# A change to a kernel

A Trainium2 kernel in raw Bass. Each change is traced through the code before it is run; then its result is given, and at the end why.

## The inputs

The reference program's inputs, by name, type and shape:

~~~text
L0_attn_hidden_states: float32 [16, 512, 128]
L0_attn_Wq: float32 [128, 128]
L0_attn_bq: float32 [128]
L0_attn_Wk: float32 [128, 128]
L0_attn_bk: float32 [128]
L0_attn_Wv: float32 [128, 128]
L0_attn_bv: float32 [128]
L0_attn_Wo: float32 [128, 128]
L0_attn_bo: float32 [128]
L0_attn_rel_bias: float32 [32, 16]
L0_ffn_W1: float32 [8, 128, 512]
L0_ffn_b1: float32 [8, 512]
L0_ffn_W2: float32 [8, 512, 128]
L0_ffn_b2: float32 [8, 128]
L0_ffn_Wg: float32 [128, 8]
L0_ffn_bg: float32 [8]
~~~

## The kernel

This version passes the check below. Parts that the changes do not touch are left out, as marked.

~~~python
from contextlib import ExitStack
import numpy as np
import concourse.bass as bass
from concourse import mybir
from concourse.alu_op_type import AluOpType as ALU
F32 = mybir.dt.float32
BF16 = mybir.dt.bfloat16
F16 = mybir.dt.float16
I32 = mybir.dt.int32
U32 = mybir.dt.uint32
ACT = mybir.ActivationFunctionType
AXX = mybir.AxisListType.X
P = 128
S = 512
D = 128
H = 16
HD = D // H
T = S // P
BUCKETS = 32
FAR = 59
HALF = 64
NPARTS = 3
STACK = NPARTS * NPARTS * HD
STEPS = (S // HALF - 1) * NPARTS
ROWS1 = STACK + STEPS
ROWS2 = ROWS1 + NPARTS
UH = 8
BW = 2 * HALF - 6
B1W = P + HALF
FWD = 192
BIAS_SCALE = 16.0
LOW_SCALE = 2048.0
LEAD = 12
EPS = 1e-5
RSQRT_SEED = 1597463007.0
NEWTON = 3
LN_STEPS = 4 + 4 * NEWTON
E = 8
TOPK = 2
DFF = 512
FT = DFF // P
TILE = 2 * P
TJ = TILE // P
ROW = D + 4
ID_COL, W_COL = D, D + 1
C_IDS = 0
C_IOTA8 = C_IDS + T
C_SIGN = C_IOTA8 + E
C_BASE = C_SIGN + E
C_PADID = C_BASE + E
C_IOTA = C_PADID + TJ
DEEP = 4
class Seq:
    def __init__(self, i, p):
        self.i, self.p, self.b = i, p, 2 * i + p
    def next(self, k):
        return Seq(self.i + (self.p + k) // 2, (self.p + k) % 2)
    @property
    def known(self):
        return isinstance(self.b, int)
def layer(nc, ctx, nb, io, out):
    sb = lambda name, shape, dt: ctx.enter_context(nc.sbuf_tensor(name, shape, dt))
    pb = lambda name, shape, dt: ctx.enter_context(nc.psum_tensor(name, shape, dt))
    sem = lambda name: ctx.enter_context(nc.semaphore(name))
    dram = lambda name, shape, dt: nc.dram_tensor(name, shape, dt, kind="Internal").ap()
# ... lines 66 to 70 left out
    wq = sb("wq", [P, D], F32)
    wk = sb("wk", [P, D], F32)
    wv = sb("wv", [P, D], F32)
    wo = sb("wo", [P, D], F32)
    bq = sb("bq", [P, 1], F32)
    bqs = sb("bqs", [P, 1], F32)
    bk = sb("bk", [P, 1], F32)
# ... lines 78 to 83 left out
    qst = [stacks[0:ROWS2, n, 0] for n in range(4)]
    kst = [stacks[0:ROWS2, n, 1] for n in range(4)]
# ... lines 86 to 97 left out
    qparts = sb("qparts", [P, NPARTS, S], BF16)
    kparts = sb("kparts", [P, NPARTS, S], BF16)
# ... lines 100 to 106 left out
        for name, shape in (("stats", [P, T, 6]), ("mv", [P, T, 2]), ("ln_a", [P, T]), ("ln_y", [P, T]), ("ln_t", [P, T])))
# ... lines 108 to 117 left out
    order = sb("order", [P, 2, P], BF16)
    rows = sb("rows", [P, T, TOPK, ROW], F32)
    padrows = sb("padrows", [P, TJ, ROW], F32)
    rowst = sb("rowst", [P, S], F32)
    logits = sb("logits", [P, T, E], F32)
    top = sb("top", [P, T, E], F32)
    topi = sb("topi", [P, T, E], U32)
    choice = sb("choice", [P, T, TOPK], F32)
    chosen = sb("chosen", [P, T * TOPK, E], F32)
    picked = sb("picked", [P, T * TOPK, E], F32)
    chosenb = sb("chosenb", [P, T, E], BF16)
    gate_d = sb("gate_d", [P, T], F32)
    gate_e = sb("gate_e", [P, T], F32)
    gate_s = sb("gate_s", [P, T], F32)
    token_base = sb("token_base", [P, 1], F32)
    counts = sb("counts", [P, E], F32)
    place = sb("place", [P, T, E], F32)
    slot_f = sb("slot_f", [P, T * TOPK], F32)
    slot_i = sb("slot_i", [P, T * TOPK], U32)
    b1col = sb("b1col", [P, E * DFF // P], F32)
# ... lines 138 to 145 left out
    tab_gelu = q32[:, 2 * ntiles:3 * ntiles]
    tab_silu = k32[:, 0:ntiles]
    tab_half = k32[:, ntiles:2 * ntiles]
    tab_pad = k32[:, 2 * ntiles:2 * ntiles + E].bitcast(I32)
    s1p = [pb(f"s1p{n}", [P, S], F32) for n in range(2)]
    s2p = [pb(f"s2p{n}", [P, 2, S], F32) for n in range(2)]
    pvp = pb("pvp", [P, S], F32)
    misc = pb("misc", [P, S], F32)
    bias_scr = dram("bias_scr", (H, S), F32)
    qk_scr = [dram(f"qk_scr{n}", (2, NPARTS, P, S), BF16) for n in range(2)]
    ctx_scr = [dram(f"ctx_scr{n}", (4, P, S), F32) for n in range(2)]
    m_scr = [dram(f"m_scr{n}", (NPARTS, UH * T, P), BF16) for n in range(2)]
    disp = dram("disp", (E * region + TILE, ROW), F32)
    b_scr = dram("b_scr", (NPARTS, E * DFF + E * D), BF16)
    rden_scr = [dram(f"rden_scr{n}", (P, S // HD), F32) for n in range(2)]
    flat0 = pt[0][:].rearrange("p a t s -> p (a t s)")
    bias_rows = pt[1][0:H, 0, 0, :]
    toep2 = flat0[:, 0:H * BW].rearrange("p (h w) -> p h w", h=H)
    at = H * BW
# ... lines 165 to 175 left out
    before = cut(0, 1024, ntiles * E).rearrange("p (n e) -> p n e", e=E)
# ... lines 177 to 204 left out
    band1_set = sem("band1_set")
# ... lines 206 to 211 left out
    steps_out = [sem(f"steps_out{n}") for n in range(2)]
    static_in = [sem(f"static_in{n}") for n in range(2)]
# ... lines 214 to 224 left out
    qk_out = [sem(f"qk_out{n}") for n in range(2)]
    stack_in = [sem(f"stack_in{n}") for n in range(4)]
# ... lines 227 to 250 left out
    chosen_set = sem("chosen_set")
# ... lines 252 to 278 left out
    dummy_out = sem("dummy_out")
    dispatch_started = sem("dispatch_started")
    stats_seen = sem("stats_seen")
    logits_seen = sem("logits_seen")
    split_started = sem("split_started")
    add_started = sem("add_started")
    apply_started = sem("apply_started")
    double_started = sem("double_started")
    LAST = nb - 1
    PROLOGUE = ["xt0", "q0", "k0", "v0", "xt1", "q1", "k1", "bias", "m0"]
    SLOT = ["gate", "rank", "m_mid", "v", "xt", "q", "k", "out", "m_end", "rowst"]
    TAIL = ["gate_a", "rank_a", "out", "rowst", "gate_b", "rank_b"]
    def slot_jobs(b):
        jobs = list(SLOT)
        if b == 0:
            jobs = [j for j in jobs if j not in ("out", "rowst")]
        if b < 2:
            jobs = [j for j in jobs if j not in ("gate", "rank")]
        if b + 2 > LAST:
            jobs = [j for j in jobs if j not in ("xt", "q", "k")]
        if b == LAST:
            jobs = [j for j in jobs if j not in ("v", "m_end")]
        return jobs
    def misc_count(seq, job):
        if not seq.known:
            return len(PROLOGUE) + len(slot_jobs(0)) + len(slot_jobs(1)) + len(SLOT) * (seq.b - 2) + SLOT.index(job) + 1
        before = len(PROLOGUE) + sum(len(slot_jobs(b)) for b in range(min(seq.b, nb)))
        return before + (TAIL if seq.b > LAST else slot_jobs(seq.b)).index(job) + 1
    def out_count(seq):
        return misc_count(seq.next(1), "out")
    def head_no(seq, h):
        return H * seq.b + h
    def slots(emit, eng):
        emit(Seq(0, 0))
        emit(Seq(0, 1))
        if nb > 4:
            with eng.Fori(1, nb // 2 - 1) as i:
                emit(Seq(i, 0))
                emit(Seq(i, 1))
        emit(Seq(nb // 2 - 1, 0))
        emit(Seq(nb // 2 - 1, 1))
    def ahead(seq, h):
        g = h + LEAD
        s = seq.next(g // H)
        return None if s.known and s.b > LAST else (s, g % H)
    def unit_buf(seq, h):
        return 2 * seq.p + h // UH
    def unit_no(seq, h):
        return 2 * seq.b + h // UH
    turns = ntiles // DEEP
    def tile_loop(emit, eng):
        emit(0)
        with eng.Fori(1, turns - 1) as m:
            emit(m)
        emit(turns - 1)
    def at_least(eng, sem_, value, from_):
        if not isinstance(from_, int) or from_ >= 0:
            eng.wait_ge(sem_, value)
    by_tile = lambda ap: ap.rearrange("(j p) r -> p j r", p=P)
    def experts_loads(sp):
# ... lines 339 to 341 left out
        for e in range(E):
            row = sp.value_load(tab_pad[0:1, e:e + 1], min_val=0, max_val=E * region)
            sp.dma_start(by_tile(disp[bass.ds(row, TILE)]), padrows[:]).then_inc(padded, 16)
        sp.wait_ge(brow_in, 32)
        sp.wait_ge(w_in, 32)
# ... lines 347 to 349 left out
        def load_tile(n, k):
            row = sp.value_load(tab_row[0:1, bass.ds(n, 1)], min_val=0, max_val=E * region)
            at_least(sp, xgt_full, n - DEEP + 1, n - DEEP)
            at_least(sp, meta_set, n - DEEP + 1, n - DEEP)
            sp.dma_start(xg[k], by_tile(disp[bass.ds(row, TILE)])).then_inc(xg_in[k], 16)
        def load_w1(n, k):
            off = sp.value_load(tab_off[0:1, bass.ds(n, 1)], min_val=0, max_val=(E - 1) * DFF)
            at_least(sp, h_full, n - DEEP + 1, n - DEEP)
            sp.dma_start(w1t[k], w1[:, bass.ds(off, DFF)]).then_inc(w1_in[k], 16)
            sp.dma_start(b1t[k], b1rows[:, bass.ds(off, DFF)]).then_inc(w1_in[k], 16)
# ... lines 360 to 363 left out
        def turn(m):
            for k in range(DEEP):
                n = DEEP * m + k
                left = ntiles - n if isinstance(n, int) else DEEP
                if left > DEEP or not isinstance(n, int):
                    load_tile(n + DEEP, k)
                if left > 3:
                    load_w1(n + 3, (k + 3) % DEEP)
# ... lines 372 to 378 left out
        def transpose_rows(n, k, m):
            pe.wait_ge(xg_in[k], 16 * (m + 1))
            at_least(pe, xgt_set, n - 1, n - 2)
            for j in range(TJ):
                mm = nc.tensor.transpose(xgtp[k % 2][:, P * j:P * j + P], xg[k][:, j, 0:D], ident[:])
            mm.then_inc(xgt_full, 1)
        def hidden(n, k, m):
            pe.wait_ge(w1_in[k], 32 * (m + 1))
            pe.wait_ge(xgt_set, n + 1)
            at_least(pe, silu_set, n - 1, n - 2)
            for f in range(FT):
                nc.tensor.matmul(hp[k % 2][:, f, :], w1t[k][:, P * f:P * f + P], xgt[k % 2], start=True, stop=False)
                mm = nc.tensor.matmul(hp[k % 2][:, f, :], b1t[k][:, P * f:P * f + P], ones3[:], start=False, stop=True)
            mm.then_inc(h_full, 1)
        def back(n, k):
            off = pe.value_load(tab_off[0:1, bass.ds(n, 1)], min_val=0, max_val=(E - 1) * DFF)
            pe.wait_ge(acts_set, n + 1)
            at_least(pe, y_set, n - 1, n - 2)
            for j in range(TJ):
                for f in range(FT):
                    nc.tensor.matmul(yp[k % 2][:, j, :], acts[k % 2][:, f, P * j:P * j + P], w2[:, bass.ds(off + P * f, D)],
                                     start=(f == 0), stop=False)
                mm = nc.tensor.matmul(yp[k % 2][:, j, :], ones3[:, 0:P], b2rows[:, bass.ds(off, D)], start=False, stop=True)
            mm.then_inc(y_full, 1)
# ... lines 403 to 407 left out
        def turn(m):
            for k in range(DEEP):
                n = DEEP * m + k
                left = ntiles - n if isinstance(n, int) else DEEP
                if left > 3:
                    transpose_rows(n + 3, (k + 3) % DEEP, m + (k + 3) // DEEP)
                if left > 2:
                    hidden(n + 2, (k + 2) % DEEP, m + (k + 2) // DEEP)
                back(n, k)
        tile_loop(turn, pe)
    def experts_functions(act):
        act.wait_ge(tables_set, 1)
        def copy_rows(n, k):
            act.wait_ge(xgt_full, n + 1)
            at_least(act, h_full, n - 1, n - 2)
            nc.scalar.copy(xgt[k % 2], xgtp[k % 2]).then_inc(xgt_set, 1)
        def functions(n, k):
            act.wait_ge(h_full, n + 1)
            at_least(act, acts_set, n - 1, n - 2)
            nc.scalar.activation(gelu[k % 2], hp[k % 2], ACT.Gelu, scale=tab_gelu[:, bass.ds(n, 1)])
            nc.scalar.activation(tanh[k % 2], hp[k % 2], ACT.Tanh, scale=tab_half[:, bass.ds(n, 1)]).then_inc(functions_set, 1)
        for n in range(2):
            copy_rows(n, n)
# ... lines 431 to 433 left out
        def turn(m):
            for k in range(DEEP):
                n = DEEP * m + k
                left = ntiles - n if isinstance(n, int) else DEEP
                if left > 3:
                    copy_rows(n + 3, (k + 3) % DEEP)
                if left > 2:
                    functions(n + 2, (k + 2) % DEEP)
        tile_loop(turn, act)
    def chain_on(eng, sem_, before, alone=None):
        done = [0]
        def link(ins):
            done[0] += 1
            ins.then_inc(sem_, 1)
            wait = eng.wait_ge(sem_, before + done[0])
            return wait.then_inc(alone, 1) if alone else wait
        return link
    def inverse_root(eng, n, chain, seq):
        link = chain_on(eng, chain, LN_STEPS * seq.b + 2, apply_started)
        a, y, yy = ln_a[n], ln_y[n], ln_t[n]
        link(eng.tensor_scalar(a[:], mv[n][:, :, 1], EPS, None, ALU.add))
        link(eng.tensor_scalar(y[:].bitcast(I32), a[:].bitcast(I32), -0.5, RSQRT_SEED, ALU.mult, ALU.add))
        for _ in range(NEWTON):
            link(eng.tensor_tensor(yy[:], y[:], y[:], ALU.mult))
            link(eng.tensor_tensor(yy[:], yy[:], a[:], ALU.mult))
            link(eng.tensor_scalar(yy[:], yy[:], -0.5, 1.5, ALU.mult, ALU.add))
            link(eng.tensor_tensor(y[:], yy[:], y[:], ALU.mult))
    def ln1_apply(eng, seq):
        eng.wait_ge(ln_chain, LN_STEPS * seq.b + 2).then_inc(apply_started, 1)
        inverse_root(eng, 0, ln_chain, seq)
        if not (seq.known and seq.b == 0):
            before = seq.next(-1)
            count = 1 if before.known and before.b == 0 else (
                5 if before.known and before.b == 1 else misc_count(before.next(-2), "xt"))
            eng.wait_ge(misc_full, count).then_inc(apply_started, 1)
        for t in range(T):
            ins = eng.tensor_scalar(xn[:, t, :], xin[seq.p][:, t, :], mv[0][:, t, 0:1], ln_y[0][:, t:t + 1],
                                    ALU.subtract, ALU.mult)
        ins.then_inc(xn_set, 1)
    def ln2_apply(eng, seq):
# ... lines 474 to 481 left out
        eng.tensor_scalar(rows[:, :, :, ID_COL], numbers[:, C_IDS:C_IDS + T].rearrange("p (t o) -> p t o", o=1).to_broadcast((P, T, TOPK)),
                          token_base[:], None, ALU.add).then_inc(rows_set, 1)
        eng.wait_ge(rows_set, seq.b + 1).then_inc(apply_started, 1)
        eng.tensor_scalar(token_base[:], token_base[:], float(S), None, ALU.add).then_inc(base_set, 1)
    def normalise(eng, seq):
        eng.wait_ge(norm_in, 32 * (seq.b + 1))
        eng.tensor_tensor(ctxt[:], ctxt[:], rdenb[:], ALU.mult).then_inc(ctxt_set, 1)
    def split(eng, seq, k, count, src, parts):
        eng.wait_ge(misc_free, count)
        if not (seq.known and seq.b == 0):
            eng.wait_ge(qk_out[k], 16 * seq.b).then_inc(split_started, 1)
        base = 6 * seq.b + 3 * k
        eng.tensor_copy(parts[:, 0, :], src[:]).then_inc(parts_chain, 1)
        eng.wait_ge(parts_chain, base + 1)
        eng.tensor_tensor(rest[:], src[:], parts[:, 0, :], ALU.subtract).then_inc(parts_chain, 1)
        eng.wait_ge(parts_chain, base + 2).then_inc(split_started, 1)
        eng.tensor_copy(parts[:, 1, :], rest[:]).then_inc(parts_chain, 1)
        eng.wait_ge(parts_chain, base + 3)
        eng.tensor_tensor(parts[:, 2, :], rest[:], parts[:, 1, :], ALU.subtract).then_inc(qk_parts, 1)
    def experts_vectors(dve):
# ... lines 502 to 527 left out
        link(nc.vector.tensor_tensor(tab_t, tab_t, before[:, :, E - 1], ALU.mult))
        nc.vector.tensor_tensor(tab_row, tab_r, tab_t, ALU.add).then_inc(tables_set, 1)
        def take_numbers(n, k, m):
            dve.wait_ge(xg_in[k], 16 * (m + 1))
            at_least(dve, y_out, 32 * (n - DEEP + 1), n - DEEP)
            nc.vector.tensor_copy(ids[k], xg[k][:, :, ID_COL])
            nc.vector.tensor_copy(wts[k], xg[k][:, :, W_COL]).then_inc(meta_set, 1)
        def activations(n, k):
            dve.wait_ge(functions_set, n + 1)
            nc.vector.scalar_tensor_tensor(tanh[k % 2], tanh[k % 2], tab_silu[:, bass.ds(n, 1)], hp[k % 2], ALU.add, ALU.mult).then_inc(silu_set, 1)
            dve.wait_ge(silu_set, n + 1)
            at_least(dve, y_full, n - 1, n - 2)
            nc.vector.scalar_tensor_tensor(acts[k % 2], tanh[k % 2], 0.5, gelu[k % 2], ALU.mult, ALU.add).then_inc(acts_set, 1)
        def weigh(n, k):
            dve.wait_ge(y_full, n + 1)
            at_least(dve, y_out, 32 * (n - 1), n - 2)
            for j in range(TJ):
                ins = nc.vector.tensor_scalar(yw[k % 2][:, j, :], yp[k % 2][:, j, :], wts[k][:, j:j + 1], None, ALU.mult)
            ins.then_inc(y_set, 1)
# ... lines 547 to 550 left out
        def turn(m):
            for k in range(DEEP):
                n = DEEP * m + k
                left = ntiles - n if isinstance(n, int) else DEEP
                if left > 1:
                    activations(n + 1, (k + 1) % DEEP)
                weigh(n, k)
                if left > 2:
                    take_numbers(n + 2, (k + 2) % DEEP, m + (k + 2) // DEEP)
        tile_loop(turn, dve)
    def experts_scatters(pool):
        pool.wait_ge(x2_out, 16 * nb)
        pool.wait_ge(dummy_out, 16)
        def turn(m):
            for k in range(DEEP):
                n = DEEP * m + k
                at_least(pool, y_out, 32 * n, n - 1)
                pool.wait_ge(y_set, n + 1).then_inc(add_started, 1)
                for j in range(TJ):
                    pool.indirect_dma_start(out, bass.IndirectOffsetOnAxis(ids[k][:, j:j + 1], 0), yw[k % 2][:, j, :], None, compute_op=ALU.add).then_inc(y_out, 16)
        tile_loop(turn, pool)
    block = ctx.enter_context(nc.Block())
    @block.sync
    def _(sp):
        for dst, src in ((rel[:], io["rel"]), (onehot, io["onehot"]), (stepmask, io["stepmask"])):
            sp.dma_start(dst, src).then_inc(bias_consts_in, 16)
        def load_x(seq):
            if not (seq.known and seq.b < 2):
                sp.wait_ge(xn_set, seq.b - 1)
            sp.dma_start(xin[seq.p][:], io["x"][bass.ds(seq.b, 1)].rearrange("o (t p) d -> p (o t) d", p=P)).then_inc(x_in[seq.p], 16)
        def store_parts(seq):
            sp.wait_ge(qk_parts, 2 * seq.b + 1)
            sp.dma_start(qk_scr[seq.p][0].rearrange("i p s -> p i s"), qparts[:]).then_inc(qk_out[0], 16)
            sp.wait_ge(qk_parts, 2 * seq.b + 2)
            sp.dma_start(qk_scr[seq.p][1].rearrange("i p s -> p i s"), kparts[:]).then_inc(qk_out[1], 16)
        def load_stack(seq, half):
            buf = 2 * seq.p + half
            if not (seq.known and seq.b < 2):
                sp.wait_ge(s2_full, 2 * (H * (seq.b - 2) + UH * (half + 1)))
            for k in range(2):
                sp.wait_ge(qk_out[k], 16 * (seq.b + 1))
            for i in range(NPARTS):
                for j in range(NPARTS):
                    r = HD * (NPARTS * i + j)
                    for dst, which, part in ((qst, 0, i), (kst, 1, j)):
                        src = qk_scr[seq.p][which, part].rearrange("(h d) s -> d h s", d=HD)
                        sp.dma_start(dst[buf][r:r + HD], src[:, UH * half:UH * half + UH, :]).then_inc(stack_in[buf], 16)
        def store_ctx(seq, g):
            sp.wait_ge(ctx_copied, 4 * seq.b + g + 1)
            sp.dma_start(ctx_scr[seq.p][g], ctxu[g % 2][:]).then_inc(ctx_out[g % 2], 16)
        load_x(Seq(0, 0))
        load_x(Seq(0, 1))
        static_rows = io["kstatic"].rearrange("r (o s) -> r o s", o=1).to_broadcast((ROWS2 - STACK, UH, S))
        sp.wait_ge(dummy_set, 1)
        sp.dma_start(by_tile(out[tokens:]), padrows[:, :, 0:D]).then_inc(dummy_out, 16)
        for dst, src in ((ident[:], io["ident"]), (wq[:], io["wq"]), (wk[:], io["wk"]),
                         (bq[:], io["bq"].rearrange("(p o) -> p o", o=1)), (bk[:], io["bk"].rearrange("(p o) -> p o", o=1))):
            sp.dma_start(dst, src).then_inc(proj_in, 16)
        sp.wait_ge(bias_sb, 1)
        sp.dma_start(bias_scr, bias_rows).then_inc(bias_out, 16)
        for dst, src in ((wv[:], io["wv"]), (bv[:], io["bv"].rearrange("(p o) -> p o", o=1)),
                         (pick[:], io["pick"].rearrange("k p n -> p k n")), (numbers[:], io["numbers"])):
            sp.dma_start(dst, src).then_inc(consts_in, 16)
        sp.wait_ge(bias_out, 16)
        sp.dma_start(toep1, bass.AP(bias_scr.tensor, FWD, [[1, P], [S, H], [1, B1W]])).then_inc(toep_in, 16)
        for lo in (0, HALF):
            sp.dma_start(toep2[lo:lo + HALF], bass.AP(bias_scr.tensor, 0, [[1, HALF], [S, H], [1, BW]])).then_inc(toep_in, 16)
        for half in range(2):
            sp.wait_ge(steps_set, half + 1)
            for buf in (half, half + 2):
                sp.dma_start(qst[buf][STACK:ROWS1], steprows).then_inc(steps_out[half], 16)
            if half == 0:
                sp.dma_start(kst[0][STACK:ROWS2], static_rows).then_inc(static_in[0], 16)
                store_parts(Seq(0, 0))
                load_stack(Seq(0, 0), 0)
        for buf in range(1, 4):
            sp.dma_start(kst[buf][STACK:ROWS2], static_rows).then_inc(static_in[1], 16)
        load_stack(Seq(0, 0), 1)
        for dst, src in ((wg[:], io["wg"]), (order[:], io["order"]), (wo[:], io["wo"]),
                         (bg[:], io["bg"].rearrange("(o e) -> o e", o=1).to_broadcast((P, E))),
                         (bo[:], io["bo"].rearrange("(o d) -> o d", o=1).to_broadcast((P, D)))):
            sp.dma_start(dst, src).then_inc(late_consts_in, 16)
        sp.wait_ge(pads_set, 1)
        sp.dma_start(by_tile(disp[E * region:]), padrows[:]).then_inc(padded, 16)
# ... lines 635 to 642 left out
        def slot(seq):
# ... lines 644 to 649 left out
            if not first:
                if not (seq.known and seq.b == 1):
                    sp.wait_ge(misc_free, out_count(seq.next(-2)))
                sp.dma_start(xres[:], io["x"][bass.ds(prev.b, 1)].rearrange("o (t p) d -> p (o t) d", p=P)).then_inc(xres_in, 16)
                store_ctx(prev, 2)
            if not last:
# ... lines 656 to 667 left out
        def finish_ctx(seq):
            store_ctx(seq, 3)
            sp.wait_ge(ctx_out[0], 32 * (seq.b + 1))
            sp.wait_ge(ctx_out[1], 32 * (seq.b + 1))
            heads = ctx_scr[seq.p].rearrange("g (c r) s -> (g c) r s", r=32)
            sp.dma_start(den[:], heads[:, HD, :].rearrange("h (j n) -> h j n", j=HD)).then_inc(den_in, 16)
            sp.dma_start(ctxt[:], heads[:, 0:HD, :]).then_inc(norm_in, 16)
            sp.wait_ge(rden_set, seq.b + 1)
            sp.dma_start(rden_scr[seq.p], rden[:]).then_inc(rden_out, 16)
            sp.wait_ge(rden_out, 16 * (seq.b + 1))
            sp.dma_start(rdenb[:], rden_scr[seq.p].rearrange("(h o j) n -> h o (j n)", j=HD, o=1).to_broadcast((H, HD, S))).then_inc(norm_in, 16)
        def store_x2(seq):
            sp.wait_ge(misc_free, out_count(seq))
            sp.dma_start(out[0:tokens].rearrange("(b t p) d -> b p t d", p=P, t=T)[bass.ds(seq.b, 1)].rearrange("o p t d -> p (o t) d"),
                         x2[:]).then_inc(x2_out, 16)
        def load_expert_weights():
            sp.wait_ge(s2_full, 2 * H * LAST)
            sp.wait_ge(bcol_out, 32)
            sp.wait_ge(pv_done, 4 * T * LAST)
            sp.dma_start(b1rows, b_scr[:, 0:E * DFF]).then_inc(brow_in, 16)
            sp.dma_start(w1.rearrange("d (e f) -> d e f", e=E), io["w1"].rearrange("e d f -> d e f")).then_inc(w_in, 16)
            sp.dma_start(w2.rearrange("f (e d) -> f e d", d=D), io["w2"].rearrange("e (t f) d -> f (e t) d", f=P)).then_inc(w_in, 16)
# ... lines 690 to 699 left out
    def _(pe):
        filled = [0]
        def open_misc(count):
            if not (isinstance(count, int) and count == 1):
                pe.wait_ge(misc_free, count - 1)
        def job_xt(seq, count):
            open_misc(count)
            pe.wait_ge(xn_set, seq.b + 1)
            for t in range(T):
                mm = nc.tensor.transpose(misc[:, P * t:P * t + P], xn[:, t, :], ident[:])
            mm.then_inc(misc_full, 1)
        def job_project(seq, count, w, xt_count):
            open_misc(count)
            pe.wait_ge(misc_free, xt_count)
            nc.tensor.matmul(misc[:], w[:], xnt[seq.p][:], start=True, stop=True).then_inc(misc_full, 1)
        def job_v(seq, count):
            open_misc(count)
            for t in range(T):
                mm = nc.tensor.matmul(misc[:, D * t:D * t + D], xnt[seq.p][:, P * t:P * t + P], wv[:], start=True, stop=True)
            mm.then_inc(misc_full, 1)
        def job_m(seq, half, count):
            open_misc(count)
            pe.wait_ge(s1_free, 4 * (head_no(seq, UH * half) + UH))
            nc.tensor.transpose(misc[0:UH * T, 0:P], negm[half][:], ident[:]).then_inc(misc_full, 1)
        def job_out(seq, count):
            open_misc(count)
            pe.wait_ge(ctxt_set, seq.b + 1)
            for t in range(T):
                mm = nc.tensor.matmul(misc[:, D * t:D * t + D], ctxt[:, P * t:P * t + P], wo[:], start=True, stop=True)
            mm.then_inc(misc_full, 1)
        def job_rowst(seq, count):
            open_misc(count)
            pe.wait_ge(rows_set, seq.b + 1)
            for t in range(T):
                mm = nc.tensor.transpose(misc[:, P * t:P * t + P], rows[:, t, 0, 0:D], ident[:])
            mm.then_inc(misc_full, 1)
        def job_gate(seq, count):
            open_misc(count)
            for t in range(T):
                mm = nc.tensor.matmul(misc[:, E * t:E * t + E], rowst[:, P * t:P * t + P], wg[:], start=True, stop=True)
            mm.then_inc(misc_full, 1)
        def job_rank(seq, count):
            open_misc(count)
            pe.wait_ge(chosen_set, seq.b + 1)
            for t in range(T + 1):
                dst = misc[:, E * t:E * t + E]
                for u in range(t):
                    mm = nc.tensor.matmul(dst, order[:, 1, :], chosenb[:, u, :], start=(u == 0), stop=(t == T and u == T - 1))
                if t < T:
                    mm = nc.tensor.matmul(dst, order[:, 0, :], chosenb[:, t, :], start=(t == 0), stop=True)
            mm.then_inc(misc_full, 1)
        def max_scores(seq, h, tiles):
            buf, hh = unit_buf(seq, h), h % UH
            if h % UH == 0 and tiles[0] == 0:
                uses = 18 * 16
                pe.wait_ge(stack_in[buf], uses * (seq.i + 1))
            for t in tiles:
                n = 4 * head_no(seq, h) + t
                if not (seq.known and n < 2):
                    pe.wait_ge(s1_free, n - 1)
                lo = max(0, P * t - HALF)
                nc.tensor.matmul(s1p[t % 2][:], qst[buf][0:ROWS1, hh, P * t:P * t + P], kst[buf][0:ROWS1, hh, :],
                                 start=True, stop=False)
                nc.tensor.matmul(s1p[t % 2][:, lo:P * t + P], pick[:, 2, :], band1[:, h, lo - P * t + HALF:],
                                 start=False, stop=True).then_inc(s1_full, 1)
        def exp_scores(seq, h, pair):
            buf, hh = unit_buf(seq, h), h % UH
            n = 2 * head_no(seq, h) + pair
            if h % UH == 0 and pair == 0:
                pe.wait_ge(m_in[buf], 16 * (seq.i + 1))
            if not (seq.known and n < 2):
                pe.wait_ge(exp_done, n - 1)
            for j in range(2):
# ... lines 773 to 775 left out
                for g in range(2):
                    q0 = P * t + HALF * g
                    w = min(BW, S - q0)
                    mm = nc.tensor.matmul(out[:, q0:q0 + w], pick[:, g, :], band2[:, h, 0:w], start=False, stop=(g == 1))
            mm.then_inc(s2_full, 1)
        def weigh_values(seq, h, half):
            queries = slice(S // 2 * half, S // 2 * half + S // 2)
# ... lines 783 to 791 left out
            if half:
                mm.then_inc(pv_done, 1)
        pe.wait_ge(bias_consts_in, 48)
        nc.tensor.matmul(s2p[0][0:H, 0, :], rel[:], onehot, start=True, stop=True).then_inc(bias_ps, 1)
        nc.tensor.matmul(s2p[1][0:STEPS, 0, 0:H], onehot[:, 0:1].to_broadcast((BUCKETS, STEPS)), rel[:], start=True, stop=True).then_inc(bias_ps, 1)
        pe.wait_ge(proj_in, 5 * 16)
        for n in range(2):
            s = Seq(0, n)
            k = PROLOGUE.index(f"xt{n}") + 1
            job_xt(s, k)
            job_project(s, k + 1, wq, k)
            job_project(s, k + 2, wk, k)
            if n == 0:
                pe.wait_ge(consts_in, 4 * 16)
                job_v(s, k + 3)
        pe.wait_ge(static_in[0], 16)
        pe.wait_ge(steps_out[0], 32)
        pe.wait_ge(band1_set, 1)
        for h in range(UH):
            max_scores(Seq(0, 0), h, range(T))
        pe.wait_ge(static_in[1], 48)
        pe.wait_ge(steps_out[1], 32)
        pe.wait_ge(late_consts_in, 5 * 16)
        open_misc(PROLOGUE.index("bias") + 1)
        nc.tensor.matmul(misc[:, 0:D], bv[:].to_broadcast((P, P)), wo[:], start=True, stop=True).then_inc(misc_full, 1)
        pe.wait_ge(band_set, 1)
        job_m(Seq(0, 0), 0, len(PROLOGUE))
        for h in range(UH, LEAD):
# ... lines 820 to 873 left out
    def _(act):
        def copy_xt(seq, count):
            act.wait_ge(misc_full, count)
            nc.scalar.copy(xnt[seq.p][:], misc[:]).then_inc(misc_free, 1)
        def copy_q(seq, count):
            act.wait_ge(misc_full, count)
            if not (seq.known and seq.b == 0):
                act.wait_ge(qk_parts, 2 * seq.b - 1)
            nc.scalar.activation(q32[:], misc[:], ACT.Identity, bias=bqs[:], scale=HD ** -0.5).then_inc(misc_free, 1)
        def copy_k(seq, count):
            act.wait_ge(misc_full, count)
            if not (seq.known and seq.b == 0):
                act.wait_ge(qk_parts, 2 * seq.b)
            nc.scalar.activation(k32[:], misc[:], ACT.Identity, bias=bk[:], scale=1.0).then_inc(misc_free, 1)
        def copy_v(seq, count):
            act.wait_ge(misc_full, count)
            if seq.known and seq.b == 0:
                act.wait_ge(ones_set, 1)
            if not (seq.known and seq.b < 2):
                act.wait_ge(pv_done, 16 * (seq.b - 1))
            nc.scalar.copy(vp[seq.p][:, :, :, 0:HD], misc[:].rearrange("p (t h d) -> p t h d", t=T, h=H)).then_inc(misc_free, 1)
        def copy_rowst(seq, count):
            act.wait_ge(misc_full, count)
            nc.scalar.copy(rowst[:], misc[:]).then_inc(misc_free, 1)
        def gate_exponent(seq):
            act.wait_ge(gate_diff, seq.b + 1)
            nc.scalar.activation(gate_e[:], gate_d[:], ACT.Exp).then_inc(gate_exp, 1)
        def store_maxima(seq, half):
            act.wait_ge(m_parts, 2 * seq.b + half + 1)
            act.dma_start(m_scr[half].rearrange("s g n -> g s n"), mparts[half][:]).then_inc(m_out[half], 16)
        def load_maxima(seq, half):
            buf = 2 * seq.p + half
            act.wait_ge(m_out[half], 16 * (seq.b + 1))
            if not (seq.known and seq.b < 2):
                act.wait_ge(s2_full, 2 * (H * (seq.b - 2) + UH * (half + 1)))
            act.dma_start(qst[buf][ROWS1:ROWS2].rearrange("s h n -> s (h n)"),
                          m_scr[half].rearrange("s g n -> s (g n)")).then_inc(m_in[buf], 16)
        def copy_ctx(seq, g):
            n = 4 * seq.b + g
            act.wait_ge(pv_done, 4 * (n + 1))
            if not (seq.known and n < 2):
                act.wait_ge(ctx_out[g % 2], 16 * (2 * seq.b + g // 2))
            nc.scalar.copy(ctxu[g % 2][:], pvp[:]).then_inc(ctx_copied, 1)
# ... lines 917 to 983 left out
    def _(dve):
        def chain_of(sem_, before):
            return chain_on(dve, sem_, before)
        def measure(n, src, link):
            for t in range(T):
                ins = nc.vector.bn_stats(stats[n][:, t, :], src[:, t, :])
            link(ins).then_inc(stats_seen, 1)
            for t in range(T):
                ins = nc.vector.bn_aggr(mv[n][:, t, :], stats[n][:, t, :])
            link(ins)
        def ln1_measure(seq):
            dve.wait_ge(x_in[seq.p], 16 * (seq.i + 1))
            if not (seq.known and seq.b == 0):
                dve.wait_ge(xn_set, seq.b)
            measure(0, xin[seq.p], chain_of(ln_chain, LN_STEPS * seq.b))
        def layernorm_rows(seq):
            ln1_measure(seq)
            ln1_apply(dve, seq)
        def ln2_measure(seq, count):
            dve.wait_ge(misc_free, count)
            if not (seq.known and seq.b == 0):
                dve.wait_ge(rows_set, seq.b)
            measure(1, x2, chain_of(ln2_chain, LN_STEPS * seq.b))
        GATE_STEPS = 10
        def take_top(seq, count):
            link = chain_of(gate_chain, GATE_STEPS * seq.b)
            dve.wait_ge(misc_full, count)
            nc.vector.tensor_tensor(logits[:], misc[:, 0:T * E].rearrange("p (t e) -> p t e", t=T),
                                    bg[:].rearrange("p (o e) -> p o e", o=1).to_broadcast((P, T, E)), ALU.add).then_inc(misc_free, 1)
            dve.wait_ge(misc_free, count).then_inc(logits_seen, 1)
            for t in range(T):
                ins = nc.vector.max(top[:, t, :], logits[:, t, :])
            link(ins)
            nc.vector.tensor_tensor(gate_d[:], top[:, :, 1], top[:, :, 0], ALU.subtract).then_inc(gate_diff, 1)
        def choose(seq):
            link = chain_of(gate_chain, GATE_STEPS * seq.b + 1)
            for t in range(T):
                ins = nc.vector.max_index(topi[:, t, :], top[:, t, :], logits[:, t, :])
            link(ins)
            link(nc.vector.tensor_copy(choice[:], topi[:, :, 0:TOPK]))
            link(nc.vector.tensor_tensor(
                chosen[:], choice[:].rearrange("p t (c o) -> p (t c) o", o=1).to_broadcast((P, T * TOPK, E)),
                numbers[:, C_IOTA8:C_IOTA8 + E].rearrange("p (o e) -> p o e", o=1).to_broadcast((P, T * TOPK, E)),
                ALU.is_equal))
            both = chosen[:].rearrange("p (t c) e -> p t c e", c=TOPK)
            nc.vector.tensor_tensor(chosenb[:], both[:, :, 0, :], both[:, :, 1, :], ALU.add).then_inc(chosen_set, 1)
        def weigh_choices(seq):
            dve.wait_ge(gate_exp, seq.b + 1)
            n = GATE_STEPS * seq.b + 4
            def step(k, ins):
                ins.then_inc(gate_chain, 1)
                dve.wait_ge(gate_chain, n + k)
            step(1, nc.vector.tensor_scalar(gate_s[:], gate_e[:], 1.0, None, ALU.add))
            step(2, nc.vector.reciprocal(rows[:, :, 0, W_COL], gate_s[:]))
            step(3, nc.vector.tensor_tensor(rows[:, :, 1, W_COL], rows[:, :, 0, W_COL], gate_e[:], ALU.mult))
        def place_rows(seq, count):
            n = GATE_STEPS * seq.b + 7
            def step(k, ins):
                ins.then_inc(gate_chain, 1)
                dve.wait_ge(gate_chain, n + k)
            dve.wait_ge(misc_full, count)
            step(1, nc.vector.tensor_tensor(place[:], misc[:, 0:T * E].rearrange("p (t e) -> p t e", t=T),
                                            counts[:].rearrange("p (o e) -> p o e", o=1).to_broadcast((P, T, E)), ALU.add))
            nc.vector.tensor_tensor(counts[:], counts[:], misc[:, T * E:(T + 1) * E], ALU.add).then_inc(misc_free, 1)
            step(2, nc.vector.tensor_tensor(picked[:].rearrange("p (t c) e -> p t c e", c=TOPK), chosen[:].rearrange("p (t c) e -> p t c e", c=TOPK),
                                            place[:].rearrange("p t (o e) -> p t o e", o=1).to_broadcast((P, T, TOPK, E)), ALU.mult))
# ... lines 1050 to 1053 left out
        def split_m(seq, half, count):
# ... lines 1055 to 1057 left out
            if not (seq.known and seq.b == 0):
                dve.wait_ge(m_out[half], 16 * seq.b)
            nc.vector.tensor_copy(parts[:, 0, :], src).then_inc(m_chain, 1)
            dve.wait_ge(m_chain, 2 * u + 1)
            nc.vector.tensor_tensor(mrest[:], src, parts[:, 0, :], ALU.subtract).then_inc(misc_free, 1)
            dve.wait_ge(misc_free, count)
            nc.vector.tensor_copy(parts[:, 1, :], mrest[:]).then_inc(m_chain, 1)
            dve.wait_ge(m_chain, 2 * u + 2)
            nc.vector.tensor_tensor(parts[:, 2, :], mrest[:], parts[:, 1, :], ALU.subtract).then_inc(m_parts, 1)
        def take_maxima(seq, h, tiles=range(T)):
            half = h // UH
            for t in tiles:
                dve.wait_ge(s1_full, 4 * head_no(seq, h) + t + 1)
                nc.vector.tensor_reduce(negm[half][:, (h % UH) * T + t:(h % UH) * T + t + 1], s1p[t % 2][:], AXX,
                                        ALU.max, negate=True).then_inc(s1_free, 1)
        def invert_sums(seq):
            dve.wait_ge(den_in, 16 * (seq.b + 1))
            if not (seq.known and seq.b == 0):
                dve.wait_ge(rden_out, 16 * seq.b)
            nc.vector.reciprocal(rden[:], den[:]).then_inc(rden_set, 1)
        def add_residual(seq, count):
            dve.wait_ge(misc_full, count)
            dve.wait_ge(xres_set, seq.b + 1)
            if not (seq.known and seq.b == 0):
                dve.wait_ge(x2_out, 16 * seq.b)
                dve.wait_ge(rows_set, seq.b)
            nc.vector.tensor_tensor(x2[:].rearrange("p t d -> p (t d)"), misc[:], xres[:].rearrange("p t d -> p (t d)"),
                                    ALU.add).then_inc(misc_free, 1)
        chain = [0]
        def link(ins):
            chain[0] += 1
            ins.then_inc(bias_chain, 1)
            dve.wait_ge(bias_chain, chain[0])
        nc.vector.memset(token_base[:], 0.0)
        nc.vector.memset(rows[:], 0.0)
        nc.vector.memset(padrows[:], 0.0).then_inc(dummy_set, 1)
        layernorm_rows(Seq(0, 0))
        dve.wait_ge(bias_ps, 2)
        dve.wait_ge(bias_consts_in, 48)
        link(nc.vector.tensor_copy(delta[:], s2p[1][0:STEPS, 0, 0:H]))
        link(nc.vector.tensor_copy(dparts[:, 0, :], delta[:]))
        link(nc.vector.tensor_tensor(drest[:], delta[:], dparts[:, 0, :], ALU.subtract))
        link(nc.vector.tensor_copy(dparts[:, 1, :], drest[:]))
        link(nc.vector.tensor_tensor(dparts[:, 2, :], drest[:], dparts[:, 1, :], ALU.subtract))
# ... lines 1102 to 1104 left out
        for half in range(2):
            if half:
                k = PROLOGUE.index("q0") + 1
                split(dve, Seq(0, 0), 0, k, q32, qparts)
                split(dve, Seq(0, 0), 1, k + 1, k32, kparts)
                dve.wait_ge(steps_out[0], 32)
            for hh in range(UH):
                h = UH * half + hh
# ... lines 1113 to 1115 left out
        link(nc.vector.tensor_scalar(band1[:], toep1, 1.0 / BIAS_SCALE, None, ALU.mult))
        nc.vector.memset(band1[HALF:P, :, P:B1W], 0.0).then_inc(band1_set, 1)
        dve.wait_ge(consts_in, 4 * 16)
        nc.vector.tensor_copy(counts[:], numbers[:, C_BASE:C_BASE + E])
# ... lines 1120 to 1125 left out
        dve.wait_ge(misc_full, PROLOGUE.index("bias") + 1)
        nc.vector.tensor_tensor(bo[:], bo[:], misc[:, 0:D], ALU.add).then_inc(bo_set, 1)
        dve.wait_ge(bo_set, 1).then_inc(misc_free, 1)
        for h in range(UH, LEAD):
# ... lines 1130 to 1191 left out
        def add_out_bias(seq):
            if seq.known and seq.b == 0:
                pool.wait_ge(bo_set, 1)
            pool.wait_ge(xres_in, 16 * (seq.b + 1))
            pool.tensor_tensor(xres[:], xres[:], bo[:].rearrange("p (o d) -> p o d", o=1).to_broadcast((P, T, D)),
                               ALU.add).then_inc(xres_set, 1)
        def double_rows(seq):
            pool.wait_ge(rows_set, seq.b + 1).then_inc(double_started, 1)
            pool.tensor_copy(rows[:, :, 1, 0:D], rows[:, :, 0, 0:D]).then_inc(rows_doubled, 1)
        def dispatch(seq):
            pool.wait_ge(rows_doubled, seq.b + 1)
            pool.wait_ge(slots_set, seq.b + 1).then_inc(dispatch_started, 1)
            for t in range(T):
                for c in range(TOPK):
                    k = TOPK * t + c
                    pool.indirect_dma_start(disp, bass.IndirectOffsetOnAxis(slot_i[:, k:k + 1], 0), rows[:, t, c, :], None).then_inc(dispatched, 16)
# ... lines 1208 to 1221 left out
        for step, (dst, args) in enumerate((
                (band2[:], (toep2, 1.0 / BIAS_SCALE, None, ALU.mult)),
                (toep2[HALF:P], (toep2[HALF:P], 1.0 / BIAS_SCALE, None, ALU.mult)))):
# ... lines 1225 to 1261 left out
def buckets():
    d = np.arange(S)
    f = np.maximum(d, 1).astype(np.float32) / np.float32(16)
    large = 16 + (np.log(f) / np.float32(np.log(4.0)) * np.float32(16)).astype(np.int32)
    return np.where(d < 16, d, np.minimum(large, BUCKETS - 1))
def constants(nb):
    bf16 = mybir.dt.np(BF16)
    tokens = nb * S
    region = tokens + TILE
    ntiles = TOPK * tokens // TILE + E - 1
    ntiles += -ntiles % DEEP
    numbers = np.zeros((P, C_IOTA + ntiles), np.float32)
    lane = np.arange(P)
    numbers[:, C_IDS:C_IOTA8] = lane[:, None] + P * np.arange(T)
    numbers[:, C_IOTA8:C_SIGN] = np.arange(E)
    numbers[:, C_SIGN:C_BASE] = 1 - 2 * (np.arange(E) % 2)
    numbers[:, C_BASE:C_PADID] = region * np.arange(E)
    numbers[:, C_PADID:C_IOTA] = tokens + lane[:, None] + P * np.arange(TJ)
    numbers[:, C_IOTA:] = np.arange(ntiles)
    order = np.ones((P, 2, P), np.float32)
    order[:, 0, :] = lane[:, None] < lane[None, :]
    bucket = buckets()
    assert bucket[FAR] == BUCKETS - 1 and bucket[FAR - 1] < BUCKETS - 1
    onehot = np.zeros((BUCKETS, S), np.float32)
    for e in range(S):
        d = e - (HALF - 1) if e < FWD else FWD - 1 - (e - FWD)
        onehot[bucket[max(d, 0)], e] += 8.0
        onehot[BUCKETS - 1, e] -= 8.0
    stepmask = np.zeros((STEPS, S + NPARTS), np.float32)
    kstatic = np.zeros((ROWS2 - STACK, S), np.float32)
    for u in range(1, S // HALF):
        for s in range(NPARTS):
            r = NPARTS * (u - 1) + s
            stepmask[r, 0:HALF * u] = 1.0
            stepmask[r, S + s] = 1.0
            kstatic[r, HALF * u:HALF * u + HALF] = 1.0
    kstatic[STEPS:] = 1.0
    pick = np.zeros((3, P, P), np.float16)
    for g in range(2):
        for r in range(HALF):
            pick[g, HALF - 1 - r, HALF * g + r] = BIAS_SCALE
            pick[g, P - 1 - r, HALF * g + r] = BIAS_SCALE / LOW_SCALE
    pick[2] = np.eye(P)[::-1] * BIAS_SCALE
    return {"onehot": onehot, "stepmask": stepmask, "kstatic": kstatic.astype(bf16), "pick": pick,
            "ident": np.eye(P, dtype=np.float32), "numbers": numbers, "order": order.astype(bf16)}
NAMES = {"x": "L0_attn_hidden_states", "wq": "L0_attn_Wq", "bq": "L0_attn_bq", "wk": "L0_attn_Wk", "bk": "L0_attn_bk",
         "wv": "L0_attn_Wv", "bv": "L0_attn_bv", "wo": "L0_attn_Wo", "bo": "L0_attn_bo", "rel": "L0_attn_rel_bias",
         "w1": "L0_ffn_W1", "b1": "L0_ffn_b1", "w2": "L0_ffn_W2", "b2": "L0_ffn_b2", "wg": "L0_ffn_Wg", "bg": "L0_ffn_bg"}
def build(nc, nb, io, out):
    with ExitStack() as ctx:
        layer(nc, ctx, nb, io, out)
def kernel(**inputs):
    import concourse.bacc as bacc
    from concourse.bass_utils import run_bass_kernel_spmd
    nc = bacc.Bacc("TRN2", target_bir_lowering=False, num_devices=1)
    arrays = {name: np.ascontiguousarray(inputs[full]) for name, full in NAMES.items()}
    nb = arrays["x"].shape[0]
    arrays.update(constants(nb))
    io = {name: nc.dram_tensor(f"in_{name}", a.shape, mybir.dt.from_np(a.dtype), kind="ExternalInput").ap()
          for name, a in arrays.items()}
    out = nc.dram_tensor("out_rows", (nb * S + TILE, D), F32, kind="ExternalOutput").ap()
    build(nc, nb, io, out)
    r = run_bass_kernel_spmd(nc, [{f"in_{name}": a for name, a in arrays.items()}], core_ids=[0])
    return r.results[0]["out_rows"][0:nb * S].reshape(nb, S, D)
~~~

## The check

Each version is built for the chip and then run in the instruction-level simulator with its race detector on. The run must end, and the outputs must be finite and agree with the reference within bounds. A version can fail by a data race, a semaphore race, a deadlock, NaN or inf, wrong values, a read of memory that it has not written, or a refusal by the build. The simulator fills memory that was never written with NaN and refuses most reads of bytes that still belong to an earlier tile.

## Change 1, to the kernel above

~~~diff
--- before.py
+++ after.py
@@ -125,7 +125,7 @@
     choice = sb("choice", [P, T, TOPK], F32)
     chosen = sb("chosen", [P, T * TOPK, E], F32)
     picked = sb("picked", [P, T * TOPK, E], F32)
-    chosenb = sb("chosenb", [P, T, E], BF16)
+    chosenb = sb("chosenb", [P, T + 1, E], BF16)
     gate_d = sb("gate_d", [P, T], F32)
     gate_e = sb("gate_e", [P, T], F32)
     gate_s = sb("gate_s", [P, T], F32)
@@ -589,12 +589,13 @@
                 sp.wait_ge(s2_full, 2 * (H * (seq.b - 2) + UH * (half + 1)))
             for k in range(2):
                 sp.wait_ge(qk_out[k], 16 * (seq.b + 1))
+            rows3 = NPARTS * HD
             for i in range(NPARTS):
-                for j in range(NPARTS):
-                    r = HD * (NPARTS * i + j)
-                    for dst, which, part in ((qst, 0, i), (kst, 1, j)):
-                        src = qk_scr[seq.p][which, part].rearrange("(h d) s -> d h s", d=HD)
-                        sp.dma_start(dst[buf][r:r + HD], src[:, UH * half:UH * half + UH, :]).then_inc(stack_in[buf], 16)
+                for dst, which, first_part, step in ((qst, 0, i, 0), (kst, 1, 0, P * S)):
+                    whole = qk_scr[seq.p].tensor
+                    src = bass.AP(whole, ((which * NPARTS + first_part) * P + UH * half * HD) * S,
+                                  [[step, NPARTS], [S, HD], [HD * S, UH], [1, S]])
+                    sp.dma_start(dst[buf][rows3 * i:rows3 * i + rows3].rearrange("(j d) h s -> j d h s", d=HD), src).then_inc(stack_in[buf], 16)
         def store_ctx(seq, g):
             sp.wait_ge(ctx_copied, 4 * seq.b + g + 1)
             sp.dma_start(ctx_scr[seq.p][g], ctxu[g % 2][:]).then_inc(ctx_out[g % 2], 16)
@@ -741,18 +742,15 @@
         def job_rank(seq, count):
             open_misc(count)
             pe.wait_ge(chosen_set, seq.b + 1)
-            for t in range(T + 1):
-                dst = misc[:, E * t:E * t + E]
-                for u in range(t):
-                    mm = nc.tensor.matmul(dst, order[:, 1, :], chosenb[:, u, :], start=(u == 0), stop=(t == T and u == T - 1))
-                if t < T:
-                    mm = nc.tensor.matmul(dst, order[:, 0, :], chosenb[:, t, :], start=(t == 0), stop=True)
+            nc.tensor.matmul(misc[:, 0:(T + 1) * E], order[:, 0, :], chosenb[:].rearrange("p t e -> p (t e)"), start=True, stop=False)
+            for d in range(1, T + 1):
+                n = T + 1 - d
+                mm = nc.tensor.matmul(misc[:, E * d:E * (T + 1)], order[:, 1, :], chosenb[:, 0:n, :], start=False, stop=(d == T))
             mm.then_inc(misc_full, 1)
         def max_scores(seq, h, tiles):
             buf, hh = unit_buf(seq, h), h % UH
             if h % UH == 0 and tiles[0] == 0:
-                uses = 18 * 16
-                pe.wait_ge(stack_in[buf], uses * (seq.i + 1))
+                pe.wait_ge(stack_in[buf], 2 * NPARTS * 16 * (seq.i + 1))
             for t in tiles:
                 n = 4 * head_no(seq, h) + t
                 if not (seq.known and n < 2):
@@ -804,10 +802,12 @@
             if n == 0:
                 pe.wait_ge(consts_in, 4 * 16)
                 job_v(s, k + 3)
-        pe.wait_ge(static_in[0], 16)
-        pe.wait_ge(steps_out[0], 32)
-        pe.wait_ge(band1_set, 1)
-        for h in range(UH):
+                pe.wait_ge(static_in[0], 16)
+                pe.wait_ge(steps_out[0], 32)
+                pe.wait_ge(band1_set, 1)
+                for h in range(2):
+                    max_scores(Seq(0, 0), h, range(T))
+        for h in range(2, UH):
             max_scores(Seq(0, 0), h, range(T))
         pe.wait_ge(static_in[1], 48)
         pe.wait_ge(steps_out[1], 32)
@@ -1026,7 +1026,7 @@
                 numbers[:, C_IOTA8:C_IOTA8 + E].rearrange("p (o e) -> p o e", o=1).to_broadcast((P, T * TOPK, E)),
                 ALU.is_equal))
             both = chosen[:].rearrange("p (t c) e -> p t c e", c=TOPK)
-            nc.vector.tensor_tensor(chosenb[:], both[:, :, 0, :], both[:, :, 1, :], ALU.add).then_inc(chosen_set, 1)
+            nc.vector.tensor_tensor(chosenb[:, 0:T, :], both[:, :, 0, :], both[:, :, 1, :], ALU.add).then_inc(chosen_set, 1)
         def weigh_choices(seq):
             dve.wait_ge(gate_exp, seq.b + 1)
             n = GATE_STEPS * seq.b + 4
@@ -1089,6 +1089,7 @@
             ins.then_inc(bias_chain, 1)
             dve.wait_ge(bias_chain, chain[0])
         nc.vector.memset(token_base[:], 0.0)
+        nc.vector.memset(chosenb[:], 0.0)
         nc.vector.memset(rows[:], 0.0)
         nc.vector.memset(padrows[:], 0.0).then_inc(dummy_set, 1)
         layernorm_rows(Seq(0, 0))
~~~

### Trace

1. The diff by hunk.
 - `chosenb` grows from [P, 4, 8] to [P, 5, 8] BF16, 64 to 80 bytes a partition.
 - `load_stack` replaces 18 DMAs a half by 6. They use a hand-built DRAM pattern and split the partition rows of `qst`/`kst`.
 - `job_rank` replaces its per-tile groups by one group over `misc[:, 0:40]`.
 - `max_scores` waits on `stack_in[buf]` for 96 a use, was 288.
 - PE's prologue moves three waits and heads 0 and 1 ahead of xt1, q1, k1.
 - `choose` writes `chosenb[:, 0:T, :]`.
 - DVE gains `memset(chosenb[:], 0.0)`.

2. Size of `chosenb`. Growth is 16 bytes a partition. The total cannot be formed from the printed lines, so the sum is skipped. Its printed users are `choose`, `job_rank` and the new memset.

3. Source addresses in `load_stack`. HD = 8, UH = 8, P = 128, S = 512, and `qk_scr` is (2, 3, 128, 512). For q the offset is (i * 128 + 64 * half) * 512 with pattern [[0,3],[512,8],[4096,8],[1,512]]. Destination row 24i + 8j + d, head hh, takes q part i, row 64 * half + 8 * hh + d. The old code put part i at r = 8(3i + j) + d, rows (h d) with h = 8 * half + hh: equal. For k, `which` = 1, the offset is (384 + 64 * half) * 512 and the first step is 65536, one part, so j chooses the k part. The last trip, i = 2 and half = 1, gives q start row 320, and its reads end at row 383, the end of q part 2. The k reads end at row 384 + 2 * 128 + 127 = 767, the last row. Nothing leaves the tensor.

4. Destination of the same DMAs. `rearrange("(j d) h s -> j d h s", d=HD)` gives dim 0 three steps of 8 partitions and dim 1 eight steps of one partition. Can the second dim reach other partitions? The Trainium skill's DMA page warns that an SBUF-side pattern whose non-leading dim steps whole partitions builds and runs, but puts data in that partition's own row. The two dims here are, however, one uniform run: 8j + d for j < 3, d < 8 is exactly 0..23, so on the destination side alone they fold into [row, 24] with the same element order. Whether the builder folds them, or the simulator addresses flatly, is not printed. If neither holds, rows 24i + 8j + 1..7 go unwritten and the score matmul reads memory that was never written. This stays the main open risk, not a proved fault.

5. Counts on `stack_in`. Three i times two tensors is 6 DMAs of 16, so 96 per load. `2 * NPARTS * 16 * (seq.i + 1)` is 96 at i = 0, 192 at i = 1 and 96(i + 1) later. Each of the four buffers is loaded once per value of `seq.i`. Only the full total is awaited, so mixed completion of six DMAs does no harm. Reloading still waits on `s2_full`, and `qk_out` still precedes the reads. The rows written are 0..71; `steprows` and `static_rows` begin at STACK = 72, so they stay disjoint.

6. `job_rank` by hand. The first matmul covers columns 0..39 with `order[:, 0, :]` and `start=True`: tile t gets its own prefix and tile 4 gets a product with zeros.
 - d = 1: n = 4, columns 8..39, tiles 0..3; tile t gets the total of t - 1.
 - d = 2: n = 3, columns 16..39, tiles 0..2.
 - d = 4: n = 1, columns 32..39, tile 0.
 Tile 3 thus sums the totals of 2, 1, 0, and column block 4 sums 3, 2, 1, 0, as before. `stop` falls on d = 4.

7. Does accumulation in `misc` hold? By the Trainium skill's PSUM page, `first_mm` clears bits across the bank and sets those it writes. Every later matmul lies inside columns 0..39 and adds. There is no second `start`. Operands are 0/1 in bf16 with fp32 sums, exact. The output is 2-D and `chosenb[:, 0:n, :]` is 3-D with equal counts 32, 24, 16, 8 and contiguous elements; both are plain free-dimension patterns.

8. Who writes block 4 of `chosenb`? The memset, before `memset(rows[:])` on DVE. Later `choose` writes only blocks 0..3, so the zeros last. PE reads after `chosen_set`, which a much later DVE instruction raises; between lie semaphore waits of the DVE chain, starting with `ln_chain` after `bn_stats`. These also separate the two writes to blocks 0..3. The next slot's overwrite follows `place_rows`' `dve.wait_ge(misc_full, count)`, raised by the last rank matmul. No NaN and no unordered pair appears.

9. PE's new prologue. After v0 it waits for `static_in[0]` 16, `steps_out[0]` 32 and `band1_set` 1, then `stack_in[0]` 96. Could one of these need xt1? SP reaches static and `steps_out[0]` from `steps_set` and `bias_out`. `store_parts(Seq(0, 0))` needs DVE's two splits, which need `misc_free` 2 and 3: ACT's copies of q0 and k0, both issued by PE before. DVE's half 1 needs `steps_out[0]`, then band1 follows. `band1_set` needs no later misc job in the printed lines.

10. Does `s1_free` arrive? Heads 0 and 1 are n = 0..7. Trips n = 0, 1 need nothing, n = 2 needs `s1_free` 1 and n = 7 needs 6. DVE must take maxima before awaiting anything of xt1. The printed wait for `misc_full` 8 comes after the left-out DVE lines 1120 to 1125, where the early maxima must stand, since PE scores all eight heads before the bias job. Layernorm of block 1, wherever placed, awaits `misc_full` 1, already met. A split of block 1 on DVE before those maxima would close a cycle; those lines are left out, and `split` with `split_started` also serves another engine. No cycle follows from the printed code.

11. Misc and PSUM order. The misc job order is unchanged, so every `misc_count` holds. `max_scores` writes only `s1p[0]` and `s1p[1]`, and each reuse awaits `s1_free`. The second loop begins at h = 2 with n = 8, waiting for 7; the `stack_in[0]` wait at h = 0 already covers head 2. `pick` is loaded, since `consts_in` 64 is awaited before v0, and band1 is complete by `band1_set`.

12. Weighing. Rank sums, counts, zeros and new PE order close on printed lines. The riskiest access is the split partition destination of step 4: its address set is the uniform run 24i..24i+23 and `stack_in` 96 orders it, but its correctness rests on the two partition dims being treated as one run. After that come the hidden DVE lines of step 10. The forecast leans to a pass, with garbage or NaN in the stacks as the chief alternative.

Verdict before the run: it passes the check (chance of passing: 66 in 100).

### Result

The version was refused by the build.

~~~text
AssertionError: Cannot rearrange SBTensorHandle or PSumTensorHandle across different partitions
  line 1313, in build: layer(nc, ctx, nb, io, out)
  line 573, in layer: @block.sync
  line 626, in _: load_stack(Seq(0, 0), 0)
  line 598, in load_stack: sp.dma_start(dst[buf][rows3 * i:rows3 * i + rows3].rearrange("(j d) h s -> j d h s", d=HD), src).then_inc(stack_in[buf], 16)
~~~

## Trying a fix

Step 4 left this access open. The message settles it: at line 598, reached from `load_stack(Seq(0, 0), 0)` at line 626, the build refuses `rearrange("(j d) h s -> j d h s", d=HD)`, because it would split the 24 partitions of an SBUF view. Change 1 added that rearrange. The repair must address 24 destination rows directly and still issue six DMAs. Dropping the rearrange alone leaves a four-dimension source whose 3 and 8 steps do not merge. Storing the parts beside each other per partition lets them merge: k rows run 3d + j at step 512. Storing q three times per partition gives row 3d + j part i at step 1536. Both stacks then share row order 24i + 3d + j.

~~~diff
--- before.py
+++ after.py
@@ -153,5 +153,5 @@
     misc = pb("misc", [P, S], F32)
     bias_scr = dram("bias_scr", (H, S), F32)
-    qk_scr = [dram(f"qk_scr{n}", (2, NPARTS, P, S), BF16) for n in range(2)]
+    qk_scr = [(dram(f"q_scr{n}", (P, NPARTS, NPARTS * S), BF16), dram(f"k_scr{n}", (P, NPARTS, S), BF16)) for n in range(2)]
     ctx_scr = [dram(f"ctx_scr{n}", (4, P, S), F32) for n in range(2)]
     m_scr = [dram(f"m_scr{n}", (NPARTS, UH * T, P), BF16) for n in range(2)]
@@ -581,7 +581,8 @@
         def store_parts(seq):
             sp.wait_ge(qk_parts, 2 * seq.b + 1)
-            sp.dma_start(qk_scr[seq.p][0].rearrange("i p s -> p i s"), qparts[:]).then_inc(qk_out[0], 16)
+            copies = qparts[:].rearrange("p (o i) s -> p o (i s)", o=1).to_broadcast((P, NPARTS, NPARTS * S))
+            sp.dma_start(qk_scr[seq.p][0], copies).then_inc(qk_out[0], 16)
             sp.wait_ge(qk_parts, 2 * seq.b + 2)
-            sp.dma_start(qk_scr[seq.p][1].rearrange("i p s -> p i s"), kparts[:]).then_inc(qk_out[1], 16)
+            sp.dma_start(qk_scr[seq.p][1], kparts[:]).then_inc(qk_out[1], 16)
         def load_stack(seq, half):
             buf = 2 * seq.p + half
@@ -592,9 +593,8 @@
             rows3 = NPARTS * HD
             for i in range(NPARTS):
-                for dst, which, first_part, step in ((qst, 0, i, 0), (kst, 1, 0, P * S)):
-                    whole = qk_scr[seq.p].tensor
-                    src = bass.AP(whole, ((which * NPARTS + first_part) * P + UH * half * HD) * S,
-                                  [[step, NPARTS], [S, HD], [HD * S, UH], [1, S]])
-                    sp.dma_start(dst[buf][rows3 * i:rows3 * i + rows3].rearrange("(j d) h s -> j d h s", d=HD), src).then_inc(stack_in[buf], 16)
+                for dst, which, first_part, step in ((qst, 0, i, NPARTS * S), (kst, 1, 0, S)):
+                    src = bass.AP(qk_scr[seq.p][which].tensor, UH * half * HD * NPARTS * step + first_part * S,
+                                  [[step, rows3], [HD * NPARTS * step, UH], [1, S]])
+                    sp.dma_start(dst[buf][rows3 * i:rows3 * i + rows3], src).then_inc(stack_in[buf], 16)
         def store_ctx(seq, g):
             sp.wait_ge(ctx_copied, 4 * seq.b + g + 1)
~~~

Every stack load is now [24, 8, 512] on both sides, with no partition split. The last q read ends at 127 * 4608 + 3072 + 1024 + 511 = 589823, the last element of `q_scr`. Six DMAs still raise 96, and `qk_out` still counts 16 a store. SBUF totals do not change. New risks are the broadcast SBUF source and a left-out user of `qk_scr`; the change's own matmul shapes and early heads could also hide a second fault. Chance of passing: 72 in 100.

The patched version passed the check.

The run confirms that the build takes the unsplit destinations and that the new row order passes the check; the patched version was not run on a chip. The patch cures the fault and keeps six DMAs a half and the rest of change 1. It gives up a single copy of q in DRAM: `q_scr` holds each part three times. No run tested its hunks apart, nor a flat destination with the old four-dimension source.

## Why change 1 failed

The rule comes from the message: a rearrange of an SBUF or PSUM handle may not go across partitions, as this split of 24 rows does, and it makes no difference that 8j + d is one uniform run of rows. The Trainium skill's DMA page gives the related rule that an SBUF-side pattern takes its partition from dim 0 only. Before the change, the plain slice `dst[buf][r:r + HD]` left dim 0 whole.

On a chip. The build refuses this version, so no program exists and nothing reaches a chip.

The trace in hindsight. Step 4 went wrong after it found the right line. It saw that both dims step partitions and cited the DMA page's warning, then argued that 0..23 "fold into [row, 24]" and treated the case as a question of addressing, with unwritten rows and NaN as the danger. It left folding by the builder open but did not count a refusal among the outcomes, and step 12 leaned to a pass. The printed code showed the contrast: ACT's `qst[buf][ROWS1:ROWS2].rearrange("s h n -> s (h n)")` leaves dim 0 whole, and printed rearranges that split rows, such as `by_tile(disp[bass.ds(row, TILE)])`, act on DRAM. The dim-0 rule does not itself foretell a refusal, for the page says that such a pattern builds and runs; it was this contrast that made a refusal an outcome to weigh. The patched version needed no split: it changed the DRAM layout until the rows merged.

To carry over. When a change rearranges an SBUF or PSUM operand, check whether the rearrange splits the partition dim, even where the rows form one uniform run; the builder refused it here, while the layout on the DRAM side could be changed to suit.
